# A change to a kernel

A Trainium2 kernel in raw Bass. Each change is traced through the code before it is run; then its result is given, and at the end why.

## The inputs

From the reference program:

~~~python
kernel_name = 'mk_flamingo_gated_d2_seqx_r8_3d45a7'
~~~

The reference program's inputs, by name, type and shape:

~~~text
x: float32 [8, 128, 512]
ctx_4096: float32 [8, 128, 512]
mask_1x1xSxS2_ff0: float32 [1, 1, 128, 128]
g_xattn: float32 [2]
g_ffn: float32 [2]
L0_ffn_W_base: float32 [512, 512]
L0_ffn_b_base: float32 [512]
L0_ffn_W_gate: float32 [8, 512]
L0_ffn_A: float32 [8, 16, 512]
L0_ffn_B: float32 [8, 512, 16]
L1_xattn_Wq: float32 [4096, 512]
L1_xattn_Wk: float32 [1024, 512]
L1_xattn_Wv: float32 [1024, 512]
L1_xattn_Wo: float32 [512, 4096]
L1_xattn_q_norm_w: float32 [128]
L1_xattn_k_norm_w: float32 [128]
L1_ffn_lora_A: float32 [8, 16, 512]
L1_ffn_lora_B: float32 [8, 512, 16]
L1_ffn_W: float32 [512, 512]
L1_ffn_bias: float32 [512]
L1_ffn_lora_weights: float32 [8]
~~~

## The kernel

This version passes the check below. Parts that the changes do not touch are left out, as marked.

~~~python
from contextlib import ExitStack
import concourse.bass as bass
from concourse import mybir
F32 = mybir.dt.float32
F32R = mybir.dt.float32r
ALU = mybir.AluOpType
ACT = mybir.ActivationFunctionType
AX = mybir.AxisListType
P = 128
B = 8
D = 512
CH = D // P
G = 8
HG = 4
E = 8
R = 16
ER = E * R
TOPK = 9
BL = P // 32
NEG = -(2.0 ** 127)
LN_EPS = 1e-5
RMS_EPS = 1e-5
(K_FWD, V_RE, V_IM, W_RE, W_IM, C_INV1, C_INV2, O_INV1, O_INV2, IDENT) = range(10)
N_DFT = 10
def need(eng, sem, value, hold=False):
    if isinstance(value, int) and value <= 0:
        return
    eng.wait_ge(sem, value)
    if hold and not isinstance(value, int):
        eng.nop(nofuse=True)
def cols(start, n):
    return slice(start, start + n) if isinstance(start, int) else bass.ds(start, n)
def flamingo_kernel(nc, x, ctx_n, ctx_t, mask, gates, dft_d, wbase_d, wag_d, bb_d, bcat_d,
                    wq_d, wkv_d, wo_d, qn_d, kn_d, lA_d, lB_d, lw_d, w1_d, b1_d, out):
    N = G * B
    RING = 4
    WKV_AT, WO_AT = 0, 3
    WQ_AT = {1: (0,), 2: (1,), 4: (2,), 5: (3,)}
    FIRST_WQ_AT = {4: (0, 1), 5: (2, 3)}
    FOLD = N - B
    STAT, BIAS, TURN, FEED = N - B + 4, N - B + 5, N - B + 5, N - B + 6
    with ExitStack() as top:
        def sem(name):
            return top.enter_context(nc.semaphore(name))
        def sb(name, shape, dt=F32):
            return top.enter_context(nc.sbuf_tensor(name, shape, dt))
        pair = [top.enter_context(nc.psum_tensor(f"pair{i}", [P, 1024], F32)) for i in range(4)]
        bank = [pair[i // 2][:, i % 2 * 512:(i % 2 + 1) * 512] for i in range(8)]
        with ExitStack() as first:
            def early(name, shape):
                return first.enter_context(nc.sbuf_tensor(name, shape, F32))
# ... lines 52 to 115 left out
        with ExitStack() as routing:
            wag = routing.enter_context(nc.sbuf_tensor("wag", [P, CH, ER + E], F32))
# ... lines 118 to 148 left out
        def turned_rows(b):
            return n2T[:] if b < B - 1 else dft[:, W_IM:W_IM + CH, :].rearrange("p m t -> p (m t)")
        def q_spectrum(b):
            return base_bank if b == 1 else corr_bank
        def n2_bank(b):
            return wi_bank if b < B - 1 else route_bank
        s_bank = bank[0].rearrange("p (i t) -> p i t", i=BL)
        o_bank, y_bank = bank[6], bank[7]
        def buf(n):
            return 1 + (n % 2 if n >= 3 else 0)
        def last_in_buf(n):
            return n if n < 3 else (0 if n == 3 else n - 1)
        def q_bank(n):
            return bank[2 * buf(n)]
        def kv_bank(n):
            return pair[buf(n)][:, HG * P:(HG + 2) * P]
        def qk_bank(n):
            return pair[buf(n)][:, 0:(HG + 1) * P].rearrange("p (h t) -> p h t", h=HG + 1)
        def v_bank(n):
            return pair[buf(n)][:, (HG + 1) * P:(HG + 2) * P]
        def queries(n, i):
            return qkT[n % 2][:, i, 0:HG, :].rearrange("p h y -> p (h y)")
        qk_dram = [nc.dram_tensor(f"qk_scratch{i}", (BL, P // BL, BL, (HG + 1) * P // BL), F32, kind="Internal").ap()
                   for i in range(2)]
        p_dram = [nc.dram_tensor(f"p_scratch{i}", (BL, P // BL, BL, HG * P // BL), F32, kind="Internal").ap()
# ... lines 174 to 176 left out
        CUTS = (0, 1, 3, B)
# ... lines 178 to 225 left out
        g_hi = sem("a_g_high")
        g_lo = sem("a_g_low")
        ct_hi = sem("a_ctx_turned_high")
        ct_lo = sem("a_ctx_turned_low")
        ld_wq = [sem(f"c_wq_loaded{c}") for c in range(CH)]
        ld_wo = [sem(f"c_wo_loaded{h}") for h in range(HG)]
        ld_wkv = sem("c_wkv_loaded")
        ld_mask = sem("c_mask_loaded")
        ld_norm = [sem("c_q_norm_loaded"), sem("c_k_norm_loaded")]
        wq_h = sem("c_wq_high")
        wq_l = sem("c_wq_low")
        wkv_h = sem("c_wkv_high")
        wkv_l = sem("c_wkv_low")
        wqk_done = sem("c_wqk")
        wo_h = sem("c_wo_high")
        wo_l = sem("c_wo_low")
        s_done = sem("c_scores")
        qkv_done = sem("c_qkv")
        qk_turned = sem("c_qk_blocks_turned")
        p_turned = sem("c_prob_blocks_turned")
        qk_out = [sem(f"c_qk_blocks_written{i}") for i in range(2)]
        p_out = [sem(f"c_prob_blocks_written{i}") for i in range(2)]
        qk_in = [sem(f"c_qk_exchanged{i}") for i in range(2)]
        p_in = [sem(f"c_probs_exchanged{i}") for i in range(2)]
        o_done = sem("c_o")
        y_done = sem("c_y")
        o_h = sem("c_o_high")
        p_h = sem("c_p_high")
        exped = sem("c_exp")
        qk_sq = sem("c_qk_squared")
        k_h = sem("c_keys_scaled")
        v_h = sem("c_v_high")
        y_add = sem("c_y_added")
        masked = sem("c_scores_masked")
        maxed = sem("c_max")
        p_l = sem("c_p_low")
        o_l = sem("c_o_low")
        recip = sem("c_sum_reciprocal")
        qk_ss = sem("c_qk_squares_summed")
        v_l = sem("c_v_low")
        qk_nat = sem("c_qk_normed")
        normed = sem("c_probs_normed")
        qk_eps = sem("c_qk_eps")
        qk_root = sem("c_qk_root")
        ld_d = [sem(f"d_loaded{i}") for i in range(5)]
        coefd = sem("d_coef")
        folded = sem("d_folded")
        we_sum = sem("d_weight_sum")
        we_h = sem("d_weight_high")
        we_l = sem("d_weight_low")
        d_stats = sem("d_stats")
        d_root = sem("d_root")
        d_norm = sem("d_norm")
        d_bias = sem("d_bias")
        turned = sem("d_turned")
        t_h = sem("d_turned_high")
        t_l = sem("d_turned_low")
        mm = sem("d_product")
        ysum = sem("d_y")
        stored = [sem("d_stored0"), sem("d_stored1")]
        PICK = 4
        WARM = 10
        ROUTE = 6
        H = P // 2
        def xb(b):
            return xres[:, b * D:(b + 1) * D]
        def has(b):
            return 0 <= b < B
        def on(n):
            return 0 <= n < N
        def batch(n, first):
            return n - first if 0 <= n - first < B else None
        def chunk(n, first):
            return n - first if 0 <= n - first < CH else None
        def at(n):
            return slice(n % B * P, (n % B + 1) * P)
        def slots(slot):
            for n in range(1, FEED + B + 1):
                slot(n)
        def wkv_at(n):
            return on(n) and on(n + B) and n == (3 if n < B else n // B * B + WKV_AT)
        def wq_at(n):
            if not on(n) or not on(n + B):
                return ()
            return (FIRST_WQ_AT if n < B else WQ_AT).get(n % B, ())
        def landed(n):
            return 16 * (n // 2 + 1)
        with nc.Block() as block:
            @block.sync
            def _(sp):
                def load_batches(i):
                    a, z = CUTS[i], CUTS[i + 1]
                    sp.dma_start(xres[:, a * D:z * D].rearrange("p (b d) -> p b d", d=D),
                                 x[a:z].rearrange("b p d -> p b d")).then_inc(ld_x[i], 16)
                def load_ctx(b):
                    need(sp, k_fwd, 3 * (b - 1))
                    sp.dma_start(ctxn[:, b % 2, :], ctx_n[b]).then_inc(ld_c[b % 2], 16)
                def load_turned_ctx(b):
                    need(sp, ct_lo, b)
                    sp.dma_start(ctxt[:].rearrange("p c t -> p (c t)"), ctx_t[b]).then_inc(ld_ct, 16)
                load_batches(0)
                sp.dma_start(dft[:, 0:V_IM + 1, :], dft_d[:, 0:V_IM + 1, :]).then_inc(ld_dft[0], 16)
                load_ctx(0)
                sp.dma_start(dft[:, V_IM + 1:N_DFT, :], dft_d[:, V_IM + 1:N_DFT, :]).then_inc(ld_dft[1], 16)
                load_batches(1)
                load_ctx(1)
                sp.dma_start(gates_in[:], gates[:]).then_inc(ld_g, 16)
                load_turned_ctx(0)
                sp.dma_start(wag[:], wag_d[:]).then_inc(ld_w[1], 16)
                sp.dma_start(wbase[:], wbase_d[:]).then_inc(ld_w[0], 16)
                sp.dma_start(bb[:], bb_d[:]).then_inc(ld_w[3], 16)
                sp.dma_start(bcat[:], bcat_d[:]).then_inc(ld_w[2], 16)
                load_ctx(2)
                load_batches(2)
                load_ctx(3)
                load_turned_ctx(1)
                sp.dma_start(wkv_raw[:], wkv_d[0]).then_inc(ld_wkv, 16)
                for c in range(CH):
                    sp.dma_start(wq_raw[:, c, :], wq_d[c]).then_inc(ld_wq[c], 16)
                sp.dma_start(norm_w[:, 0:1], qn_d[:]).then_inc(ld_norm[0], 16)
                sp.dma_start(norm_w[:, 1:2], kn_d[:]).then_inc(ld_norm[1], 16)
                for b in range(3, B):
                    if b > 3:
                        load_ctx(b)
                    load_turned_ctx(b - 1)
                load_turned_ctx(B - 1)
                sp.wait_ge(corr, B)
                for h in range(HG):
                    sp.dma_start(wo_raw[:, h, :], wo_d[h]).then_inc(ld_wo[h], 16)
                def load_wkv(g):
                    sp.wait_ge(wkv_l, 2 * g)
                    sp.dma_start(wkv_raw[:], wkv_d[g]).then_inc(ld_wkv, 16)
                def load_wq(g, c):
                    sp.wait_ge(wq_l, CH * (g - 1) + c + 1)
                    sp.dma_start(wq_raw[:, c, :], wq_d[CH * g + c]).then_inc(ld_wq[c], 16)
                def load_wo(g, h):
                    sp.wait_ge(wo_l, HG * (g - 1) + h + 1)
                    sp.dma_start(wo_raw[:, h, :], wo_d[HG * g + h]).then_inc(ld_wo[h], 16)
                def write_blocks(n, tile, dram, turned, read, done):
                    sp.wait_ge(turned, n + 1)
                    if n >= 2:
                        sp.wait_ge(read[n % 2], landed(n - 2))
                    q = P // BL
                    for i in range(BL):
                        sp.dma_start(dram[n % 2][:, :, i, :].rearrange("j z r -> z j r"),
                                     tile[i * q:(i + 1) * q, :].rearrange("z (j r) -> z j r", j=BL)).then_inc(
                                         done[n % 2], 16)
                def write_qk(n):
                    write_blocks(n, qk_blocks, qk_dram, qk_turned, qk_in, qk_out)
                def write_probs(n):
                    write_blocks(n, p_blocks, p_dram, p_turned, p_in, p_out)
                def read_qk(n):
                    sp.wait_ge(qk_out[n % 2], BL * landed(n))
                    need(sp, s_done, n - 1)
                    sp.dma_start(qkT[n % 2][:].rearrange("p i h y -> p (i h y)"),
                                 qk_dram[n % 2].rearrange("j z i r -> (j z) (i r)")).then_inc(qk_in[n % 2], 16)
                def read_probs(n):
                    sp.wait_ge(p_out[n % 2], BL * landed(n))
                    need(sp, p_h, n)
                    need(sp, p_l, n)
                    sp.dma_start(pTf[:], p_dram[n % 2].rearrange("j z h r -> (j z) (h r)")).then_inc(p_in[n % 2], 16)
                load_wkv(1)
                for c in range(CH):
                    load_wq(1, c)
                sp.wait_ge(w_fwd, 2 * B)
                sp.dma_start(maskt, mask[:]).then_inc(ld_mask, 16)
                for n in range(-1, N + 1):
                    g, b = n // B, n % B
                    if on(n + 1):
                        write_qk(n + 1)
                    if on(n - 1):
                        write_probs(n - 1)
                    if on(n + 1):
                        read_qk(n + 1)
                    if on(n - 1):
                        read_probs(n - 1)
                    if n > 0 and g + 2 < G:
                        if wkv_at(n - 1):
                            load_wkv(g + 2)
                        for c in wq_at(n - 1):
                            load_wq(g + 2, c)
                    if n > 0 and g + 1 < G and b == WO_AT + 1:
                        for h in range(HG):
                            load_wo(g + 1, h)
                    if n == (G - 2) * B + WKV_AT + 1:
                        sp.dma_start(lw[:], lw_d[:]).then_inc(ld_d[2], 16)
                        sp.wait_ge(wkv_l, 2 * G)
                        sp.dma_start(lA, lA_d[:]).then_inc(ld_d[0], 16)
                        sp.dma_start(lBc, lB_d[:]).then_inc(ld_d[1], 16)
                    if n == (G - 2) * B + 6:
                        sp.wait_ge(wq_l, CH * G)
                        sp.dma_start(w1[:], w1_d[:]).then_inc(ld_d[3], 16)
                    if n == (G - 1) * B + WO_AT + 1:
                        sp.wait_ge(wo_l, HG * G)
                        sp.dma_start(bg, b1_d[:]).then_inc(ld_d[4], 16)
                for b in range(B):
                    sp.wait_ge(ysum, b + 1)
                    if b >= 2:
                        sp.wait_ge(stored[b % 2], 16 * (b // 2))
                    sp.dma_start(out[b], y[b % 2]).then_inc(stored[b % 2], 16)
                for i in range(2):
                    sp.wait_ge(stored[i], 16 * B // 2)
            @block.gpsimd
            def _(pool):
                pool.memset(prod1[:, 0:P], 0.0).then_inc(zeros, 1)
                pool.memset(neghalf[:], -0.5).then_inc(consts, 1)
                pool.memset(ninth[:], NEG).then_inc(consts, 1)
                pool.memset(lg[:], NEG).then_inc(consts, 1)
                pool.memset(two[:], NEG).then_inc(consts, 1)
                pool.wait_ge(consts, 4)
                def scale_and_shift(stats, root, norm, mv, sc, n):
                    pool.wait_ge(stats, 2 * n + 2)
                    pool.tensor_scalar(mv[:, 1:2], mv[:, 1:2], LN_EPS, None, ALU.add).then_inc(root, 1)
                    pool.wait_ge(root, 3 * n + 1)
                    need(pool, norm, n)
                    pool.tensor_tensor(sc[:, 0:1], mv[:, 1:2], neghalf[:, 0:1], ALU.pow).then_inc(root, 1)
                    pool.wait_ge(root, 3 * n + 2)
                    pool.tensor_scalar(sc[:, 1:2], mv[:, 0:1], sc[:, 0:1], -1.0, ALU.mult,
                                       ALU.mult).then_inc(root, 1)
                def f_scale(b):
                    scale_and_shift(f_stats, f_root, f_norm, f_mv, f_sc, b)
                def h_scale(b):
                    scale_and_shift(h_stats, h_root, h_norm, h_mv, h_sc, b)
                def g_scale(b):
                    scale_and_shift(g_stats, g_root, g_norm, g_mv, g_sc, b)
                def low_turned_ctx(b):
                    here = slice(b * P, (b + 1) * P)
                    pool.wait_ge(ct_hi, b + 1)
                    pool.tensor_tensor(cT_lo[:, :, here], ctxt[:], cT_hi[:, :, here].bitcast(F32),
                                       ALU.subtract).then_inc(ct_lo, 1)
                def low_rows(b):
                    here = slice(b * P, (b + 1) * P)
                    pool.wait_ge(g_hi, b + 1)
                    pool.tensor_tensor(nT_lo[:, :, here], turned_rows(b).rearrange("p (c t) -> p c t", c=CH),
                                       nT_hi[:, :, here].bitcast(F32), ALU.subtract).then_inc(g_lo, 1)
                def add_bias(b):
                    if b == 0:
                        pool.wait_ge(bias_gated, 1)
                    pool.wait_ge(h_norm, b + 1)
                    pool.tensor_tensor(xb(b), xb(b), bb[:], ALU.add).then_inc(h_bias, 1)
                def lag_weights(b):
                    pool.wait_ge(picked, PICK * b + 4)
                    pool.tensor_tensor(wlagn[:], wlag[:], wrec[:].unsqueeze(2).broadcast_to([P, CH, P]),
                                       ALU.mult).then_inc(w_norm, 1)
                def sums(b):
                    pool.wait_ge(o_prod, 4 * b + 2)
                    pool.tensor_tensor(op[0][:], op[0][:], op[1][:], ALU.add).then_inc(o_sum, 1)
                    pool.wait_ge(o_prod, 4 * b + 4)
                    pool.tensor_tensor(op[2][:], op[2][:], op[3][:], ALU.subtract).then_inc(o_sum, 1)
                def low_wkv(g, halves=(0, 1)):
                    pool.wait_ge(wkv_h, g + 1)
                    for i in halves:
                        w = slice(i * D, (i + 1) * D)
                        pool.tensor_tensor(wkv_lo[g % 2][:, w], wkv_raw[:, w], wkv_hi[g % 2][:, w].bitcast(F32),
                                           ALU.subtract).then_inc(wkv_l, 1)
                def low_wq(g, c):
                    k = g % 2 * CH + c
                    pool.wait_ge(wq_h, CH * g + c + 1)
                    if g == 1 and c == 0:
                        pool.wait_ge(w_fwd, 2 * B)
                        pool.wait_ge(h_out, B)
                        pool.wait_ge(h_bias, B)
                    pool.tensor_tensor(wq_lo[k], wq_raw[:, c, :], wq_hi[k].bitcast(F32),
                                       ALU.subtract).then_inc(wq_l, 1)
                def low_wo(g, h):
                    pool.wait_ge(wo_h, HG * g + h + 1)
                    if g == 0 and h == 0:
                        pool.wait_ge(w_norm, B)
                        pool.wait_ge(h_out, B)
                    pool.tensor_tensor(wo_lo[:, h, :], wo_raw[:, h, :], wo_hi[:, h, :].bitcast(F32),
                                       ALU.subtract).then_inc(wo_l, 1)
                def norm_probs(n):
                    need(pool, recip, n + 1)
                    pool.tensor_tensor(prob[:], prob[:], erec[:].unsqueeze(2).broadcast_to([P, BL, P]),
                                       ALU.mult).then_inc(normed, 1)
                def inverse_norms(n):
                    need(pool, qk_ss, n + 1)
                    pool.tensor_scalar(qkse[:], qkss[:], P * RMS_EPS, None, ALU.add).then_inc(qk_eps, 1)
                    need(pool, qk_eps, n + 1)
                    need(pool, qk_nat, n)
                    pool.tensor_tensor(qkr[:], qkse[:], neghalf[:, 0:HG + 1], ALU.pow).then_inc(qk_root, 1)
                def a_slot(b):
                    if b == 3:
                        low_wkv(0)
                    if b in (4, 5):
                        for c in (2 * b - 8, 2 * b - 7):
                            low_wq(0, c)
                    if b > 0:
                        low_turned_ctx(b)
                    lag_weights(b)
                    if b == 0:
                        f_scale(2)
                        low_turned_ctx(0)
                    if has(b - 2):
                        add_bias(b - 2)
                    if has(b - 1):
                        h_scale(b - 1)
                    if has(b - 3):
                        low_rows(b - 3)
                    if has(b - 2):
                        g_scale(b - 2)
                    sums(b)
                    if b > 0 and has(b + 2):
                        f_scale(b + 2)
                def slot(n):
                    g = n // B
                    if on(n - 1):
                        norm_probs(n - 1)
                    b = batch(n, STAT)
                    if b is not None:
                        k = b % 2
                        pool.wait_ge(d_stats, 2 * b + 2)
                        pool.tensor_scalar(d_mv[:, k, 1:2], d_mv[:, k, 1:2], LN_EPS, None,
                                           ALU.add).then_inc(d_root, 1)
                        pool.wait_ge(d_root, 2 * b + 1)
                        pool.tensor_tensor(d_rstd[:, k:k + 1], d_mv[:, k, 1:2], neghalf[:, 0:1],
                                           ALU.pow).then_inc(d_root, 1)
                    if n == 1:
                        low_wo(0, 0)
                    if n == 2:
                        g_scale(B - 1)
                        low_wo(0, 2)
                    if n == 3:
                        low_rows(B - 1)
                    if n >= B and wkv_at(n):
                        low_wkv(g + 1)
                    for c in wq_at(n):
                        low_wq(g + 1, c)
                    if on(n) and n > B and n % B == WO_AT:
                        for h in range(HG):
                            low_wo(g, h)
                    if on(n + 2):
                        inverse_norms(n + 2)
                    if n == 1:
                        low_wo(0, 1)
                    if n == 2:
                        low_wo(0, 3)
                    if n < B and wkv_at(n):
                        low_wkv(g + 1)
                    c = chunk(n, FOLD + 2)
                    if c is not None:
                        pool.wait_ge(we_h, c + 1)
                        pool.tensor_tensor(we_lo[:, c, :], w1[:, c, :], we_hi[:, c, :].bitcast(F32),
# ... lines 569 to 596 left out
            def _(act):
                def normalise(dst, b, sc, root, done):
                    act.wait_ge(root, 3 * b + 3)
                    act.activation(dst, xb(b), ACT.Identity, bias=sc[:, 1:2], scale=sc[:, 0:1]).then_inc(done, 1)
                def high_turned_ctx(b):
                    act.wait_ge(ld_ct, 16 * b + 16)
                    act.activation(cT_hi[:, :, b * P:(b + 1) * P], ctxt[:], ACT.Copy).then_inc(ct_hi, 1)
                def copy_spectrum(b):
                    need(act, c_prod, 2 * b)
                    act.wait_ge(k_fwd, 3 * b + 1)
                    act.activation(kfa[:, 0, :], k_banks[0], ACT.Copy).then_inc(k_copied, 1)
                def copy_swapped(b):
                    act.activation(kfa[0:H, 1, :], k_banks[0][H:P, :], ACT.Copy).then_inc(k_copied, 1)
                    act.activation(kfa[H:P, 1, :], k_banks[0][0:H, :], ACT.Copy).then_inc(k_copied, 1)
                def copy_quarter(b, i):
                    need(act, o_prod, 4 * (b - 1))
                    act.wait_ge(k_fwd, 3 * b + 2 + i)
                    act.activation(kfb[:, b % 2 * 2 + i, :], k_banks[1 - i], ACT.Copy).then_inc(k_copied, 1)
                def lag_exponents(b):
                    act.wait_ge(picked, PICK * b + 1)
                    act.activation(ntop[:], top8[:, :, 0], ACT.Copy, scale=-1.0).then_inc(top_neg, 1)
                    act.wait_ge(top_neg, b + 1)
                    act.wait_ge(picked, PICK * b + 2)
                    for j in range(CH):
                        act.activation(corr_bank[:, j * P:(j + 1) * P], corr_bank[:, j * P:(j + 1) * P], ACT.Exp,
                                       bias=ntop[:, j:j + 1]).then_inc(e_lag, 1)
                def copy_lags(b):
                    act.wait_ge(w_trans, b + 1)
                    act.activation(wT[:], wi_bank, ACT.Copy).then_inc(w_copied, 1)
                def copy_rows(b):
                    act.wait_ge(h_trans, b + 1)
                    act.activation(n1T[:].rearrange("p c t -> p (c t)"), h_bank, ACT.Copy).then_inc(h_copied, 1)
                def route_exponents(b):
                    act.wait_ge(h_step, ROUTE * b + 2)
                    act.activation(two[:, 0:2], lg8[:, 0:2], ACT.Copy).then_inc(h_exp, 1)
                    act.activation(nlg[:], lg8[:, 0:1], ACT.Copy, scale=-1.0).then_inc(h_exp, 1)
                    act.wait_ge(h_exp, 3 * b + 2)
                    act.activation(eg, lg[:, 0:E], ACT.Exp, bias=nlg[:]).then_inc(h_exp, 1)
                def copy_hw(b):
                    act.wait_ge(hw_trans, b + 1)
                    act.activation(hwT[:], h_bank[:, 0:P], ACT.Copy).then_inc(hw_copied, 1)
                def high_rows(b):
                    act.wait_ge(g_trans, b + 1)
                    need(act, g_lo, b)
                    act.activation(turned_rows(b), n2_bank(b), ACT.Copy).then_inc(g_copied, 1)
                    act.wait_ge(g_copied, b + 1)
                    act.activation(nT_hi[:, :, b * P:(b + 1) * P], turned_rows(b).rearrange("p (c t) -> p c t", c=CH),
                                   ACT.Copy).then_inc(g_hi, 1)
                def high_wkv(g):
                    act.wait_ge(ld_wkv, 16 * g + 16)
                    need(act, qkv_done, B * (g - 1))
                    if g == 1:
                        act.wait_ge(f_out, B)
                    act.activation(wkv_hi[g % 2][:], wkv_raw[:], ACT.Copy).then_inc(wkv_h, 1)
                def high_wq(g, c):
                    act.wait_ge(ld_wq[c], 16 * g + 16)
                    need(act, qkv_done, B * (g - 1))
                    if g == 1 and c == 0:
                        act.wait_ge(h_out, B)
                    act.activation(wq_hi[g % 2 * CH + c], wq_raw[:, c, :], ACT.Copy).then_inc(wq_h, 1)
                def high_wo(g, h):
                    act.wait_ge(ld_wo[h], 16 * g + 16)
                    need(act, y_done, B * g)
                    if g == 0 and h == 0:
                        act.wait_ge(o_prod, 4 * B)
                    act.activation(wo_hi[:, h, :], wo_raw[:, h, :], ACT.Copy).then_inc(wo_h, 1)
                def high_out(n):
                    need(act, o_done, n + 1)
                    need(act, y_done, n)
                    act.activation(oT_hi[:], o_bank, ACT.Copy).then_inc(o_h, 1)
                def high_probs(n):
                    act.wait_ge(p_in[n % 2], landed(n))
                    need(act, o_done, n)
                    act.activation(pT_hi[:], pTf[:], ACT.Copy).then_inc(p_h, 1)
                def exponents(n):
                    need(act, maxed, n + 1)
                    need(act, p_turned, n)
                    for i in range(BL):
                        t = act.activation(prob[:, i, :], score[:, i, :], ACT.Exp, bias=nmax[:, i:i + 1],
                                           accum_out=esum[:, i:i + 1])
                    t.then_inc(exped, 1)
                def squares(n):
                    need(act, qkv_done, n + 1)
                    need(act, qk_ss, n)
                    act.activation(qksq[:], qk_bank(n), ACT.Square).then_inc(qk_sq, 1)
                def scale_keys(n):
                    act.wait_ge(qk_in[n % 2], landed(n))
                    need(act, s_done, n)
                    act.activation(kT[:].rearrange("p (i y) -> p i y", i=BL), qkT[n % 2][:, :, HG, :], ACT.Copy,
                                   scale=wqk[:]).then_inc(k_h, 1)
                def high_v(n):
                    need(act, qkv_done, n + 1)
                    need(act, o_done, n - 3)
                    if n >= 3:
                        act.wait_ge(qk_nat, n + 1)
                    act.activation(v_hi[:, n % RING, :], v_bank(n), ACT.Copy).then_inc(v_h, 1)
                def high_batch(b):
                    act.wait_ge(turned, b + 1)
                    act.activation(tT_hi[:, :, b * P:(b + 1) * P], t_bank.rearrange("p (c t) -> p c t", c=CH),
                                   ACT.Copy).then_inc(t_h, 1)
# ... lines 697 to 735 left out
                def slot(n):
                    g, b, c = n // B, n % B, chunk(n, FOLD + 2)
                    if on(n - 3):
                        high_out(n - 3)
                    if on(n) and n > B and b == WO_AT:
                        for h in range(HG):
                            high_wo(g, h)
                    if on(n) and n < N - 2:
                        scale_keys(n)
                    if n == 2:
# ... lines 746 to 749 left out
                    if on(n - 2):
                        high_probs(n - 2)
                    if n > 2 and on(n + 1):
                        high_v(n + 1)
                    if wkv_at(n):
# ... lines 755 to 757 left out
                    if c is not None:
                        act.wait_ge(we_sum, c + 1)
                        act.wait_ge(qkv_done, N - 4)
                        act.activation(we_hi[:, c, :], w1[:, c, :], ACT.Copy).then_inc(we_h, 1)
                    if on(n + 2) and n != 2:
                        squares(n + 2)
                    if n == 1:
                        for h in range(HG):
                            high_wo(0, h)
                    if n == 2:
                        normalise(n2[:], B - 1, g_sc, g_root, g_norm)
                    if on(n + 1) and n >= N - 3:
                        scale_keys(n + 1)
                    if on(n):
# ... lines 772 to 814 left out
            def _(pe):
                def three_pass(out, l_hi, l_lo, r_hi, r_lo, start, stop):
                    pe.matmul(out, l_hi, r_hi, start=start, stop=False)
                    pe.matmul(out, l_hi, r_lo, start=False, stop=False)
                    return pe.matmul(out, l_lo, r_hi, start=False, stop=stop)
                def q_transform(b):
                    pe.wait_ge(f_norm, b + 1)
                    if b >= 2:
                        pe.wait_ge(picked, PICK * b - 1)
                    pe.matmul(q_spectrum(b), dft[:, K_FWD, :], nx[:], start=True, stop=True).then_inc(q_fwd, 1)
                def ctx_transform(b, i):
                    if i == 0:
                        pe.wait_ge(ld_c[b % 2], 16 * (b // 2) + 16)
                    need(pe, k_copied, (5 * b, 5 * b - 1, 5 * b + 3)[i])
                    pe.matmul(k_banks[i % 2], dft[:, K_FWD + i, :], ctxn[:, b % 2, :], start=True,
                              stop=True).then_inc(k_fwd, 1)
                def correlation(b):
                    pe.wait_ge(c_prod, 2 * b + 2)
                    if b == 1:
                        pe.wait_ge(picked, PICK * b - 1)
                    for j in range(CH):
                        w = slice(j * P, (j + 1) * P)
                        pe.matmul(corr_bank[:, w], prod1[:, w], dft[:, C_INV1, :], start=True, stop=False)
                        t = pe.matmul(corr_bank[:, w], prod2[:, w], dft[:, C_INV2, :], start=False, stop=True)
                    t.then_inc(corr, 1)
                def turn_hw(b):
                    pe.wait_ge(h_step, ROUTE * (b + 1))
                    pe.wait_ge(h_copied, b + 1)
                    pe.transpose(h_bank[:, 0:P], hw[:], dft[:, IDENT, :]).then_inc(hw_trans, 1)
                def inverse(b):
                    pe.wait_ge(o_sum, 2 * b + 2)
                    pe.matmul(wr_bank, dft[:, O_INV1, :], op[0][:], start=True, stop=False)
                    pe.matmul(wr_bank, dft[:, O_INV2, :], op[2][:], start=False, stop=True).then_inc(f_out, 1)
                def base_products(b, chunks=range(CH)):
                    need(pe, h_added, b)
                    for c in chunks:
                        pe.matmul(base_bank, n1T[:, c, :], wbase[:, c, :], start=(c == 0), stop=False)
                def routed_product(b):
                    pe.wait_ge(hw_copied, b + 1)
                    pe.matmul(base_bank, hwT[:], bcat[:], start=False, stop=True).then_inc(h_out, 1)
                def turn_lags(b):
                    pe.wait_ge(w_norm, b + 1)
                    need(pe, g_copied, b - 2)
                    need(pe, o_prod, 4 * b)
                    for j in range(CH):
                        t = pe.transpose(wi_bank[:, j * P:(j + 1) * P], wlagn[:, j, :], dft[:, IDENT, :])
                    t.then_inc(w_trans, 1)
                def lag_transforms(b):
                    pe.wait_ge(w_copied, b + 1)
                    need(pe, f_added, b)
                    pe.matmul(wr_bank, dft[:, W_RE, :], wT[:], start=True, stop=True).then_inc(w_fwd, 1)
                    pe.matmul(wi_bank, dft[:, W_IM, :], wT[:], start=True, stop=True).then_inc(w_fwd, 1)
                def turn_rows(b):
                    pe.wait_ge(h_norm, b + 1)
                    need(pe, hw_copied, b)
                    for c in range(CH):
                        t = pe.transpose(h_bank[:, c * P:(c + 1) * P], n1[:, c * P:(c + 1) * P], dft[:, IDENT, :])
                    t.then_inc(h_trans, 1)
# ... lines 873 to 939 left out
                def project_qkv(n):
                    project_q(n, range(CH))
                    project_kv(n).then_inc(qkv_done, 1)
# ... lines 943 to 955 left out
                def probs_v(n):
                    need(pe, p_h, n + 1)
                    need(pe, p_l, n + 1)
                    need(pe, o_h, n)
                    need(pe, o_l, n)
                    if n == 0:
                        pe.wait_ge(h_added, B)
                    three_pass(o_bank, v_hi[:, n % RING, :], v_lo[:, n % RING, :],
                               pT_hi[:], pT_lo[:], True, True).then_inc(o_done, 1)
                def fold(c, n):
                    if c == 0:
                        pe.wait_ge(ld_d[0], 16)
                        pe.wait_ge(coefd, 2)
                    need(pe, we_sum, c)
                    pe.matmul(fold_bank, lA[:, c * P:(c + 1) * P], lBc, start=True, stop=True).then_inc(folded, 1)
# ... lines 971 to 995 left out
                def a_slot(b):
# ... lines 997 to 1014 left out
                    if b == B - 2:
                        project_kv(0)
                    if b >= 2 and has(b + 2):
                        ctx_transform(b + 2, 0)
                    if has(b - 1):
# ... lines 1020 to 1099 left out
            def _(dve):
                def statistics(b, stat, mv, done, root):
                    spread(b, stat, done)
                    moments(b, stat, mv, done, root)
                def spread(b, stat, done):
                    need(dve, done, 2 * b)
                    dve.bn_stats(stat[:], xb(b)).then_inc(done, 1)
                def moments(b, stat, mv, done, root):
                    dve.wait_ge(done, 2 * b + 1)
                    need(dve, root, 3 * b)
                    dve.bn_aggr(mv[:], stat[:]).then_inc(done, 1)
                def f_first(b):
                    spread(b, f_stat, f_stats)
                def f_last(b):
                    moments(b, f_stat, f_mv, f_stats, f_root)
                def f_statistics(b):
                    if b == CUTS[2]:
                        dve.wait_ge(ld_x[2], 16)
                    f_first(b)
                    f_last(b)
                def corr_product(b, i):
                    if i == 0:
                        dve.wait_ge(q_fwd, b + 1)
                        dve.wait_ge(k_copied, 5 * b + 3)
                    dve.tensor_tensor((prod1, prod2)[i][:], q_spectrum(b), kfa[:, i, :], ALU.mult).then_inc(c_prod, 1)
# ... lines 1125 to 1136 left out
                    for j in range(CH):
                        t = dve.match_replace(rest9[:, j, :], ninth[:, j, :], rest8[:, j, :], NEG)
                    t.then_inc(lag9, 1)
                    dve.wait_ge(lag9, 2 * b + 2)
                    dve.wait_ge(e_lag, CH * b + CH)
                    need(dve, w_norm, b)
                    for j in range(CH):
                        t = dve.scalar_tensor_tensor(wlag[:, j, :], rest9[:, j, :], NEG,
                                                     corr_bank[:, j * P:(j + 1) * P],
                                                     ALU.is_equal, ALU.mult, accum_out=wsum[:, j:j + 1])
                    t.then_inc(picked, 1)
                    dve.wait_ge(picked, PICK * b + 3)
                    dve.reciprocal(wrec[:], wsum[:]).then_inc(picked, 1)
                def add_lagged(b):
                    dve.wait_ge(f_out, b + 1)
                    dve.scalar_tensor_tensor(xb(b), wr_bank, gate[:, 0:1], xb(b), ALU.mult, ALU.add).then_inc(f_added, 1)
                    dve.wait_ge(f_added, b + 1)
                    statistics(b, h_stat, h_mv, h_stats, h_root)
                def add_routed(b):
                    dve.wait_ge(h_out, b + 1)
                    dve.wait_ge(h_bias, b + 1)
                    dve.scalar_tensor_tensor(xb(b), base_bank, gate[:, 1:2], xb(b), ALU.mult, ALU.add).then_inc(h_added, 1)
                    dve.wait_ge(h_added, b + 1)
                    statistics(b, g_stat, g_mv, g_stats, g_root)
                def out_products(b):
                    k = b % 2 * 2
                    dve.wait_ge(k_copied, 5 * b + 5)
                    need(dve, f_out, b)
                    dve.wait_ge(w_fwd, 2 * b + 1)
                    dve.tensor_tensor(op[0][:], wr_bank, kfb[:, k, :], ALU.mult).then_inc(o_prod, 1)
                    dve.wait_ge(w_fwd, 2 * b + 2)
                    dve.tensor_tensor(op[1][:], wi_bank, kfb[:, k + 1, :], ALU.mult).then_inc(o_prod, 1)
                    dve.tensor_tensor(op[2][:], wr_bank, kfb[:, k + 1, :], ALU.mult).then_inc(o_prod, 1)
                    dve.tensor_tensor(op[3][:], wi_bank, kfb[:, k, :], ALU.mult).then_inc(o_prod, 1)
                def route_first(b):
                    n = ROUTE * b
                    dve.wait_ge(h_low, b + 1)
                    dve.tensor_copy(lg[:, 0:E], route_bank[:, ER:ER + E]).then_inc(h_step, 1)
                    dve.wait_ge(h_step, n + 1)
                    dve.max(lg8[:], lg[:, 0:E]).then_inc(h_step, 1)
                def route_last(b):
                    n = ROUTE * b
                    dve.wait_ge(h_exp, 3 * b + 1)
                    dve.match_replace(lgr[:], two[:], lg[:], NEG).then_inc(h_step, 1)
                    dve.wait_ge(h_step, n + 3)
                    dve.wait_ge(h_exp, 3 * b + 3)
                    dve.scalar_tensor_tensor(rw[:], lgr[:, 0:E], NEG, eg, ALU.is_equal, ALU.mult,
                                             accum_out=rsum[:]).then_inc(h_step, 1)
                    dve.wait_ge(h_step, n + 4)
                    dve.reciprocal(rrec[:], rsum[:]).then_inc(h_step, 1)
                    dve.wait_ge(h_step, n + 5)
                    dve.scalar_tensor_tensor(hw[:].rearrange("p (e r) -> p e r", e=E),
                                             route_bank[:, 0:ER].rearrange("p (e r) -> p e r", e=E), rrec[:],
                                             rw[:].unsqueeze(2).broadcast_to([P, E, R]), ALU.mult,
                                             ALU.mult).then_inc(h_step, 1)
                def route(b):
                    route_first(b)
                    route_last(b)
                def add_out(n):
                    b = n % B
                    need(dve, y_done, n + 1)
                    need(dve, y_add, n)
                    dve.scalar_tensor_tensor(xb(b), y_bank, gate[:, 2:3], xb(b),
                                             ALU.mult, ALU.add).then_inc(y_add, 1)
                    if batch(n + 4, STAT) is not None:
                        k = b % 2
                        dve.wait_ge(y_add, n + 1)
                        if b >= 2:
                            dve.wait_ge(d_norm, b - 1)
                        dve.bn_stats(d_stat[:, k, :], xb(b)).then_inc(d_stats, 1)
                        dve.wait_ge(d_stats, 2 * b + 1)
                        dve.bn_aggr(d_mv[:, k, :], d_stat[:, k, :]).then_inc(d_stats, 1)
                def mask_and_max(n):
                    need(dve, s_done, n + 1)
                    need(dve, exped, n)
                    dve.tensor_tensor(score[:], s_bank, maskt,
                                      ALU.add).then_inc(masked, 1)
                    need(dve, masked, n + 1)
                    dve.tensor_reduce(nmax[:], score[:], AX.X, ALU.max, negate=True).then_inc(maxed, 1)
                def low_probs(n):
                    need(dve, p_h, n + 1)
                    dve.tensor_tensor(pT_lo[:], pTf[:], pT_hi[:].bitcast(F32), ALU.subtract).then_inc(p_l, 1)
                def turn_probs(n):
                    need(dve, normed, n + 1)
                    if n > 0:
                        dve.wait_ge(p_out[(n - 1) % 2], BL * landed(n - 1))
                    dve.transpose(p_blocks[:].rearrange("p (j i y) -> p i j y", j=BL, i=BL),
                                  prob[:].rearrange("p i (j z) -> p i j z", j=BL)).then_inc(p_turned, 1)
                def low_out(n):
                    need(dve, o_h, n + 1)
                    dve.tensor_tensor(oT_lo[:], o_bank, oT_hi[:].bitcast(F32), ALU.subtract).then_inc(o_l, 1)
                def reciprocals(n):
                    need(dve, exped, n + 1)
                    need(dve, normed, n)
                    dve.reciprocal(erec[:], esum[:]).then_inc(recip, 1)
                def sum_squares(n):
                    need(dve, qk_sq, n + 1)
                    need(dve, qk_eps, n)
                    dve.tensor_reduce(qkss[:], qksq[:], AX.X, ALU.add).then_inc(qk_ss, 1)
                def low_v(n):
                    need(dve, v_h, n + 1)
                    dve.tensor_tensor(v_lo[:, n % RING, :], v_bank(n), v_hi[:, n % RING, :].bitcast(F32),
                                      ALU.subtract).then_inc(v_l, 1)
                def scale_qk(n):
                    need(dve, qk_root, n + 1)
                    need(dve, qk_turned, n)
                    dve.tensor_tensor(qkn[:], qk_bank(n), qkr[:].unsqueeze(2).broadcast_to([P, HG + 1, P]),
                                      ALU.mult).then_inc(qk_nat, 1)
                def turn_qk(n):
                    need(dve, qk_nat, n + 1)
                    if n > 0:
                        dve.wait_ge(qk_out[(n - 1) % 2], BL * landed(n - 1))
                    dve.transpose(qk_blocks[:].rearrange("p (j h y) -> p h j y", j=BL, h=HG + 1),
                                  qkn[:].rearrange("p h (j z) -> p h j z", j=BL)).then_inc(qk_turned, 1)
                def add_batch(b):
                    dve.wait_ge(mm, b + 1)
                    dve.wait_ge(d_bias, b + 1)
                    if b >= 2:
                        dve.wait_ge(stored[b % 2], 16 * (b // 2))
                    dve.scalar_tensor_tensor(y[b % 2], f_banks[b % 2], gate[:, 3:4], xb(b),
                                             ALU.mult, ALU.add).then_inc(ysum, 1)
                def low_batch(b):
                    dve.wait_ge(t_h, b + 1)
                    dve.tensor_tensor(tT_lo[:, :, b * P:(b + 1) * P], t_bank.rearrange("p (c t) -> p c t", c=CH),
                                      tT_hi[:, :, b * P:(b + 1) * P].bitcast(F32), ALU.subtract).then_inc(t_l, 1)
                def norm_batch(b):
                    k = b % 2
                    if b == 0:
                        dve.wait_ge(wo_l, HG * G)
                    dve.wait_ge(d_root, 2 * b + 2)
                    if b >= 3:
                        dve.wait_ge(turned, b - 2)
                    dve.tensor_scalar(n3[b % 3], xb(b), d_mv[:, k, 0:1], d_rstd[:, k:k + 1],
                                      ALU.subtract, ALU.mult).then_inc(d_norm, 1)
                def constants():
                    dve.wait_ge(ld_dft[1], 16)
                    dve.tensor_copy(ident[:], dft[:, IDENT, :]).then_inc(ident_done, 1)
                    dve.wait_ge(tanhed, 1)
                    dve.wait_ge(ld_w[3], 16)
                    dve.tensor_scalar(bb[:], bb[:], gate[:, 1:2], None, ALU.mult).then_inc(bias_gated, 1)
                def a_slot(b):
                    pick_lags(b)
                    if b == 0:
                        corr_product(1, 0)
                        corr_product(1, 1)
                        constants()
                    if has(b - 1):
                        add_lagged(b - 1)
                    if b > 0:
                        corr_product(b + 1, 0)
                        corr_product(b + 1, 1)
                    if has(b - 2):
                        add_routed(b - 2)
                    if b < 2:
                        f_statistics(b + 2)
                    out_products(b)
                    if b >= 2 and has(b + 2):
                        f_first(b + 2)
                    if has(b - 1):
                        route_first(b - 1)
                    if b >= 2 and has(b + 2):
                        f_last(b + 2)
                    if has(b - 1):
                        route_last(b - 1)
                def slot(n):
                    c = chunk(n, FOLD)
                    if on(n - 1):
                        reciprocals(n - 1)
                    if n == 2:
                        sum_squares(4)
                    if on(n - 4):
                        add_out(n - 4)
                    if on(n - 3):
                        low_out(n - 3)
                    if on(n - 1):
                        turn_probs(n - 1)
                    if n >= 2 and on(n + 1):
                        low_v(n + 1)
                    if on(n - 2):
                        low_probs(n - 2)
                    if c is not None:
                        dve.wait_ge(ld_d[3], 16)
                        dve.wait_ge(folded, c + 1)
                        dve.tensor_tensor(w1[:, c, :], fold_bank, w1[:, c, :], ALU.add).then_inc(we_sum, 1)
                    if on(n + 2) and n != 2:
                        sum_squares(n + 2)
                    if on(n):
                        mask_and_max(n)
                    if on(n + 2):
                        scale_qk(n + 2)
                        turn_qk(n + 2)
                    if n == 1:
                        add_routed(B - 1)
                    if n == FOLD - 1:
                        dve.wait_ge(ld_d[1], 16)
                        dve.wait_ge(ld_d[2], 16)
                        dve.tensor_scalar(coef[:], lw[:], 2.0, None, ALU.mult).then_inc(coefd, 1)
                        dve.wait_ge(coefd, 1)
                        dve.tensor_scalar(lBc, lBc, coef[:], None, ALU.mult).then_inc(coefd, 1)
                    if batch(n, FEED + 1) is not None:
                        add_batch(batch(n, FEED + 1))
                    if n == BIAS:
                        dve.wait_ge(ld_d[4], 16)
                        dve.tensor_scalar(bg, bg, gate[:, 3:4], None, ALU.mult).then_inc(coefd, 1)
                    if batch(n, STAT) is not None:
                        norm_batch(batch(n, STAT))
                    if batch(n, TURN) is not None:
                        low_batch(batch(n, TURN))
                dve.wait_ge(ld_x[0], 16)
                f_statistics(0)
                corr_product(0, 0)
                corr_product(0, 1)
                dve.wait_ge(ld_x[1], 16)
                f_statistics(1)
                for b in range(B - 1):
                    a_slot(b)
                pick_lags(7)
                add_lagged(6)
                add_routed(5)
                dve.wait_ge(ld_norm[0], 16)
                dve.wait_ge(ld_norm[1], 16)
                dve.tensor_scalar(wqk[:], norm_w[:, 0:1], float(P) ** 0.5, None, ALU.mult).then_inc(wqk_done, 1)
                out_products(7)
                dve.wait_ge(wqk_done, 1)
                dve.tensor_scalar(wqk[:], wqk[:], norm_w[:, 1:2], None, ALU.mult).then_inc(wqk_done, 1)
                sum_squares(0)
                low_v(0)
                route(6)
                scale_qk(0)
                turn_qk(0)
                add_lagged(7)
                add_routed(6)
                sum_squares(1)
                low_v(1)
                route_first(7)
                scale_qk(1)
                route_last(7)
                turn_qk(1)
                sum_squares(2)
                dve.wait_ge(ld_mask, 16)
                mask_and_max(0)
                low_v(2)
                scale_qk(2)
                turn_qk(2)
                slots(slot)
def dft_constants():
    import numpy as np
    t = np.arange(P)
    f = np.concatenate([np.arange(0, P // 2 + 1), np.arange(1, P // 2)])
    is_im = (np.arange(P) > P // 2)[:, None]
    ph = 2 * np.pi * np.outer(f, t) / P
    fwd = np.where(is_im, -np.sin(ph), np.cos(ph))
    weight = np.where((f == 0) | (f == P // 2), 1.0, 2.0)[:, None]
    inv1 = weight * np.cos(ph) / P
    inv2 = np.where(is_im, -1, 1) * weight * np.sin(ph) / P
    theta = 2 * np.pi * (4 * np.arange(P) + 1) / (4 * P)
    w = np.exp(-1j * np.outer(theta, t))
    v = w.copy()
    v[:, P - 1] += np.exp(-1j * np.outer(theta, np.arange(P, 2 * P))).sum(1)
    m = [fwd.T, v.real.T, v.imag.T, w.real.T, w.imag.T, inv1, inv2, w.real / P, w.imag / P, np.eye(P)]
    return np.ascontiguousarray(np.stack(m, axis=1).astype(np.float32))
def kernel(**inputs):
    import numpy as np
    import concourse.bacc as bacc
    from concourse.bass_utils import run_bass_kernel_spmd
    a = {k: np.asarray(v) for k, v in inputs.items()}
    def chunked(w):
        return w.reshape(w.shape[0], CH, P).transpose(2, 1, 0)
    wk = a["L1_xattn_Wk"].reshape(G, P, CH, P).transpose(0, 3, 2, 1)
    wv = a["L1_xattn_Wv"].reshape(G, P, CH, P).transpose(0, 3, 2, 1)
    laid = {
        "x": a["x"],
        "ctx_n": a["ctx_4096"],
        "ctx_t": a["ctx_4096"].reshape(B, P, CH, P).transpose(0, 3, 2, 1).reshape(B, P, D),
        "mask": np.broadcast_to(a["mask_1x1xSxS2_ff0"].reshape(1, BL, P // BL, P),
                                (HG, BL, P // BL, P)).transpose(0, 2, 1, 3).reshape(P, BL, P),
        "gates": np.broadcast_to(np.stack([a["g_xattn"][0], a["g_ffn"][0], a["g_xattn"][1], a["g_ffn"][1]]), (P, 4)),
        "dft": dft_constants(),
        "wbase": chunked(a["L0_ffn_W_base"]),
        "wag": np.concatenate([chunked(a["L0_ffn_A"].reshape(ER, D)), chunked(a["L0_ffn_W_gate"])], axis=2),
        "bb": np.broadcast_to(a["L0_ffn_b_base"], (P, D)),
        "bcat": a["L0_ffn_B"].transpose(0, 2, 1).reshape(ER, D),
        "wq": a["L1_xattn_Wq"].reshape(G, HG * P, CH, P).transpose(0, 2, 3, 1).reshape(G * CH, P, HG * P),
        "wkv": np.concatenate([wk, wv], axis=3).reshape(G, P, CH * 2 * P),
        "wo": a["L1_xattn_Wo"].reshape(D, G * HG, P).transpose(1, 2, 0),
        "qn": a["L1_xattn_q_norm_w"].reshape(P, 1),
        "kn": a["L1_xattn_k_norm_w"].reshape(P, 1),
        "lA": a["L1_ffn_lora_A"].reshape(P, D),
        "lB": a["L1_ffn_lora_B"].transpose(0, 2, 1).reshape(P, D),
        "lw": np.repeat(a["L1_ffn_lora_weights"], R).reshape(P, 1),
        "w1": chunked(a["L1_ffn_W"]),
        "b1": np.broadcast_to(a["L1_ffn_bias"], (P, D)),
    }
    nc = bacc.Bacc("TRN2", target_bir_lowering=False, num_devices=1)
    arrays, args = {}, []
    for name, v in laid.items():
        v = np.ascontiguousarray(v)
        arrays[f"in_{name}"] = v
        args.append(nc.dram_tensor(f"in_{name}", v.shape, mybir.dt.from_np(v.dtype), kind="ExternalInput").ap())
    args.append(nc.dram_tensor("out_0", (B, P, D), F32, kind="ExternalOutput").ap())
    names = list(laid)
    by = dict(zip(names, args))
    flamingo_kernel(nc, by["x"], by["ctx_n"], by["ctx_t"], by["mask"], by["gates"], by["dft"], by["wbase"],
                    by["wag"], by["bb"], by["bcat"], by["wq"], by["wkv"], by["wo"], by["qn"], by["kn"],
                    by["lA"], by["lB"], by["lw"], by["w1"], by["b1"], args[-1])
    r = run_bass_kernel_spmd(nc, [arrays], core_ids=[0])
    return r.results[0]["out_0"]
~~~

## The check

Each version is built for the chip and then run in the instruction-level simulator with its race detector on. The run must end, and the outputs must be finite and agree with the reference within bounds. A version can fail by a data race, a semaphore race, a deadlock, NaN or inf, wrong values, a read of memory that it has not written, or a refusal by the build. The simulator fills memory that was never written with NaN and refuses most reads of bytes that still belong to an earlier tile. The race detector takes semaphore waits and drains, with what follows from them, as order. Queue order serves between TensorE's matmuls and transposes, except in the row-tile case below; on another engine it does not order a compute instruction's write after an earlier compute instruction's read, whatever the distance. It also counts as data races, when nothing orders them, two engines on one PSUM bank and 32-partition quadrant, reads included; two matmuls from different row tiles of one tiling mode into one bank and quadrant; and two Pool instructions in which different Q7 cores both read or both write the same 16 partitions, the cores being counted from each operand's start partition. A wait on an engine's compute instruction covers its earlier compute instructions. Most reads of SBUF or PSUM bytes last written under another tensor's name are refused, padding included.

## Change 1, to the kernel above

~~~diff
--- before.py
+++ after.py
@@ -393,9 +393,11 @@
                     g, b = n // B, n % B
                     if on(n + 1):
                         write_qk(n + 1)
+                    if on(n + 1) and n == 2:
+                        read_qk(n + 1)
                     if on(n - 1):
                         write_probs(n - 1)
-                    if on(n + 1):
+                    if on(n + 1) and n != 2:
                         read_qk(n + 1)
                     if on(n - 1):
                         read_probs(n - 1)
@@ -1304,6 +1306,7 @@
                         reciprocals(n - 1)
                     if n == 2:
                         sum_squares(4)
+                        low_probs(0)
                     if on(n - 4):
                         add_out(n - 4)
                     if on(n - 3):
@@ -1312,7 +1315,7 @@
                         turn_probs(n - 1)
                     if n >= 2 and on(n + 1):
                         low_v(n + 1)
-                    if on(n - 2):
+                    if n > 2 and on(n - 2):
                         low_probs(n - 2)
                     if c is not None:
                         dve.wait_ge(ld_d[3], 16)
~~~

### Trace

1. The diff, hunk by hunk.
 - Sync loop, `n == 2` only: `read_qk(3)` moves ahead of `write_probs(1)`. It touches `qkT[1]`, `qk_dram[1]`, `qk_in[1]`, `qk_out[1]` and `s_done`. The `n != 2` guard removes its old place.
 - Vector slot 2: `low_probs(0)` now follows `sum_squares(4)`. It touches `pT_lo`, `pTf`, `pT_hi`, `p_h` and `p_l`.
 - Vector slot: the old call gains `n > 2`, so slot 2 no longer makes it after `low_v(3)`.

2. Are the calls still made once each? `read_qk(n + 1)` at n=1 gives 2, at n=2 gives 3 by the new line, at n=3 gives 4. The last, n=62, gives 63. `low_probs(n - 2)` starts at slot 3 with 1, and 0 comes from the new line. The last is slot 65 with 63. `p_l` still reaches n+1 in order, so no count shifts.

3. Sync at n=2 now runs `write_qk(3)`, `read_qk(3)`, `write_probs(1)`, `read_probs(1)`. `write_qk(3)` waits `qk_turned` >= 4, which `turn_qk(3)` in Vector slot 1 supplies, and `qk_in[1]` >= landed(1) = 16. `read_qk(3)` waits `qk_out[1]` >= 4*landed(3) = 128, met by 64 from `write_qk(1)` and 64 from `write_qk(3)`. It also waits `s_done` >= 2. None of these needs `write_probs(1)`.

4. Can `s_done` = 2 depend on anything now behind that read? The body of `scores` is left out. However, `mask_and_max(1)` in Vector slot 1 already has `need(dve, s_done, n + 1)` = 2, and `turn_qk(3)` is issued after it. The preceding `write_qk(3)` therefore cannot pass before `s_done` is 2. No new block arises here.

5. The moved read loses one wait ahead of it: `sp.wait_ge(turned, n + 1)` = `p_turned` >= 2. Was that protecting `qkT[1]`? Its old contents are item 1's, read by `scale_keys(1)` and by the score product. `s_done` >= 2 covers the product, which uses `kT` made by `scale_keys(1)`. Item 3 is the next occupant, and item 2 lives in `qkT[0]`. The explicit `need(sp, s_done, n - 1)` moves with the read and is the line that guards the overwrite.

6. Semaphore ambiguity on `qk_in[1]`: the increment from 16 to 32 comes after sync itself waited for 16 in `write_qk(3)`, and after `scale_keys(1)` passed its wait at 16 on the way to `s_done` = 2. The DMA increments of `qk_out[1]` by `write_qk(3)` are all awaited at 128. `p_out[1]` receives `write_probs(1)` with its own gate unchanged.

7. Now the Vector wait on `p_h` >= 1, earlier in slot 2. Does `high_probs(0)` need something behind it, such as `turn_probs(1)` or `low_v(3)`? It waits `p_in[0]` >= 16, supplied by `read_probs(0)` in sync n=1. That read needs `p_out[0]` >= 64 from `write_probs(0)`, which needs `p_turned` >= 1 from `turn_probs(0)` in slot 1. Its `p_h` and `p_l` waits are for 0 and vanish. Sync n=1 also has `read_qk(2)`, needing `s_done` >= 1, already met. The chain never reaches Vector slot 2.

8. Scalar work before `high_probs(0)` in slot 2: `scale_keys(2)` needs `qk_in[0]` >= 32 and `s_done` >= 2, both available. Four lines under `if n == 2:` are left out. `squares(4)` is excluded from its usual place, and `high_v(3)` from its own. Their printed bodies need `qk_ss` 4, `qkv_done` 5 and `qk_nat` 4. Sums and scaling of item 3 are in Vector slot 1, and `sum_squares(4)` itself already demands `qk_sq` 5. No printed wait closes a cycle.

9. Data at the moved subtraction: `pTf` was landed before `high_probs(0)` passed `p_in[0]`, and `pT_hi` is complete at `p_h` 1. For item 0 no earlier TensorE reader of `pT_lo` exists. Operands are unchanged SBUF tensors, written under the same names. The neighbour `sum_squares(4)` writes `qkss`, which is disjoint.

10. Waits no longer ahead of `low_probs(0)` are `normed` 2, `p_out[0]` 64 and `v_h` 4. `p_in[0]` behind `p_h` implies the second. `normed` 2 covered Pool's slot-1 tail, `low_wo(0, 1)`, and `norm_probs(1)`. Those touch `wo_*`, `prob` and `erec`, not the printed names here. The allocation of `pT_lo` is left out, so an alias cannot be excluded wholly, but nothing printed shows one.

11. Downstream, `read_probs(1)` waits `p_h` 1 and `p_l` 1 before replacing `pTf`. `turn_probs(1)` keeps `normed` 2 and `p_out[0]` 64, and `low_v(3)` keeps `v_h` 4. `low_probs(1)` in slot 3 waits `p_h` 2, whose `high_probs(1)` waits `o_done` 1, so `pT_lo` is free.

12. No fault is found. The riskiest access is the earlier DMA into `qkT[1]`, closed by `need(sp, s_done, n - 1)`. The early `p_h` wait is closed by `read_probs(0)` lying in sync n=1. The forecast is a pass, with the left-out Scalar lines and allocation as the remaining doubt.

Verdict before the run: it passes the check (chance of passing: 90 in 100).

### Result

The version passed the check.

## Why change 1 passed

A near version deadlocked:

~~~text
DeadlockException: Deadlock detected!
simulate(): machine quiescent with 10 timeline(s) still parked — deadlock:
  Core 0: DVE is stuck at I-11364 (TensorTensor, kernel.py:1220): c_p_high (Sem194) is 64 and must be >= 65. Everything found on this core that adds to it has run; ACT I-4375 (Activation, kernel.py:672) is the last in program order.
  Core 0: PL is stuck at I-2400 (TensorScalarPtr, kernel.py:540): d_stats (Sem221) is 14 and must be >= 16. DVE I-11379 (BNStats, kernel.py:1208) would add 1, but comes 9 instructions after I-11364, where DVE is stuck; 1 more instruction would add to it.
[cut]
~~~

From that version to this one:

~~~diff
--- before.py
+++ after.py
@@ -1316,5 +1316,5 @@
                     if n >= 2 and on(n + 1):
                         low_v(n + 1)
-                    if n > 2:
+                    if n > 2 and on(n - 2):
                         low_probs(n - 2)
                     if c is not None:
~~~

The easiest break is the Vector queue waiting on `p_h` for an item whose `high_probs` cannot run. The moved `low_probs(0)` waits for `p_h` >= 1. `high_probs(0)` needs `p_in[0]` >= 16 from `read_probs(0)` in sync n=1, which needs `p_turned` >= 1 from `turn_probs(0)` in Vector slot 1. `read_probs(0)` and `turn_probs(0)` precede Vector slot 2. `high_probs(0)` is itself in Scalar slot 2, behind `scale_keys(2)` and four left-out lines, and the pass shows that nothing there waits on the moved call. The early `read_qk(3)` keeps `need(sp, s_done, n - 1)` = 2, which guards `qkT[1]`.

At the other end, `slots` runs n from 1 to 70. `if n > 2 and on(n - 2):` makes slot 65, item 63, the last call. The near version had only `if n > 2:`, so slot 66 issued `low_probs(64)`, which waits for `p_h` >= 65. Its message shows 64, with every increment already run.

Pool's stop follows from that. `add_out(62)` in slot 66 had brought `d_stats` to 14, and `add_out(63)` in slot 67, which would bring it to 16, stood behind the stuck subtraction.

The rule comes from the code and the message: a wait must not ask for more increments than the program issues. The simulator's pass settles nothing about the chip.

The trace in hindsight. The forecast was right. Step 7 decided it by tracing `p_h` 1 back through `read_probs(0)` to Vector slot 1, and step 2 closed the tail with "The last is slot 65 with 63". Recounted, 16, 128, 64, `s_done` 2 and `p_h` 2 all hold. Step 8 rested on left-out Scalar lines under `if n == 2:`, and step 10 on the left-out allocation of `pT_lo`. The pass settles both for the simulator: no cycle and no refused or racing alias arose. Step 4 did not see the body of `scores` but rested on the printed wait in `mask_and_max(1)`. The trace named no second fault.

To carry over. When one trip of a pipelined call is moved and its old guard is rewritten, check both ends: the moved wait's producers must precede it on every queue, and the range test must still stop the call at the last item produced.
